# A change to a kernel

A Trainium2 kernel in raw Bass for eight cores. Each change is traced through the code before it is run; then its result is given, and at the end why.

## The inputs

The reference program's inputs, by name, type and shape, before any split over the cores:

~~~text
x: float32 [2, 1024, 256]
cond_1024: float32 [2, 256]
L0_cond_wi: float32 [256, 256]
L0_cond_ni: float32 [256]
L0_cond_wf: float32 [256, 256]
L0_cond_nf: float32 [256]
L0_cond_wg: float32 [256, 256]
L0_cond_ng: float32 [256]
L0_cond_wo: float32 [256, 256]
L0_cond_no_: float32 [256]
L0_cond_gn: float32 [256]
L0_cond_wm1: float32 [2048, 256]
L0_cond_nm1: float32 [256]
L0_cond_wm2: float32 [256, 1024]
L0_cond_nm2: float32 [1024]
L0_cond_wa0: float32 [256, 256]
L0_cond_na0: float32 [256]
L0_cond_wa1: float32 [1792, 256]
L0_cond_na1: float32 [256]
L0_cond_wa2: float32 [256, 896]
L0_cond_na2: float32 [896]
L0_cond_wa3: float32 [1536, 256]
L0_cond_ba3: float32 [1536]
L0_cond_na3: float32 [256]
L0_cond_wr: float32 [1536]
L0_cond_wa4: float32 [1536, 1536]
L0_cond_ba4: float32 [1536]
L0_cond_na4: float32 [1536]
L1_cond_Wqkv: float32 [256, 768]
L1_cond_bqkv: float32 [768]
L1_cond_Wproj: float32 [256, 256]
L1_cond_bproj: float32 [256]
L1_cond_W1: float32 [256, 1024]
L1_cond_b1: float32 [1024]
L1_cond_W2: float32 [1024, 256]
L1_cond_b2: float32 [256]
L1_cond_Wt: float32 [256, 1536]
L1_cond_bt: float32 [1536]
L1_cond_g1: float32 [256]
L1_cond_be1: float32 [256]
L1_cond_g2: float32 [256]
L1_cond_be2: float32 [256]
L2_cond_g1: float32 [256]
L2_cond_w_ada1: float32 [512, 256]
L2_cond_b_ada1: float32 [512]
L2_cond_w_qkv: float32 [768, 256]
L2_cond_b_qkv: float32 [768]
L2_cond_w_proj: float32 [256, 256]
L2_cond_b_proj: float32 [256]
L2_cond_g2: float32 [256]
L2_cond_w_ada2: float32 [512, 256]
L2_cond_b_ada2: float32 [512]
L2_cond_w_fc1: float32 [1024, 256]
L2_cond_b_fc1: float32 [1024]
L2_cond_w_fc2: float32 [256, 1024]
L2_cond_b_fc2: float32 [256]
L3_cond_norm1_w: float32 [256]
L3_cond_film1_w: float32 [256, 512]
L3_cond_film1_b: float32 [512]
L3_cond_q_w: float32 [256, 256]
L3_cond_q_b: float32 [256]
L3_cond_k_w: float32 [256, 256]
L3_cond_k_b: float32 [256]
L3_cond_v_w: float32 [256, 256]
L3_cond_v_b: float32 [256]
L3_cond_proj_w: float32 [256, 256]
L3_cond_proj_b: float32 [256]
L3_cond_norm2_w: float32 [256]
L3_cond_film2_w: float32 [256, 512]
L3_cond_film2_b: float32 [512]
L3_cond_mlp_w1: float32 [256, 1024]
L3_cond_mlp_b1: float32 [1024]
L3_cond_mlp_w2: float32 [1024, 256]
L3_cond_mlp_b2: float32 [256]
~~~

## The kernel

This version passes the check below. Parts that the changes do not touch are left out, as marked.

~~~python
from contextlib import ExitStack
import numpy as np
import concourse.bass as bass
from concourse import mybir
F32 = mybir.dt.float32
BF16 = mybir.dt.bfloat16
ACT = mybir.ActivationFunctionType
ALU = mybir.AluOpType
AX = mybir.AxisListType
NCORES, BATCHES = 8, 2
GROUP = NCORES // BATCHES
P = 128
B, L, D = 1, 1024, 256
# ... lines 14 to 17 left out
TB = L // P
# ... lines 19 to 23 left out
H, HD = 16, 16
HG = 4
NG = B * H // HG
OUT6 = 6 * D
ADA_H = 64 * ((int(D * 4.0 * 2 / 3) + 255) // 64)
BANK = 512
# ... lines 30 to 64 left out
STACKS = 3
# ... lines 66 to 73 left out
        self.sem, self.base = sem, 0
    def upto(self, n):
        return self.sem, self.base + n
class Counts:
# ... lines 78 to 84 left out
    def close(self, **reached):
        for n, k in reached.items():
            self._all[n].base += k
class Chain:
    def __init__(self, count):
        self.sem, self.n = count.sem, 0
# ... lines 91 to 110 left out
    def bf16(self, *shape):
        return self._take(shape, BF16)
# ... lines 113 to 126 left out
def condition(nc, m, S, io):
# ... lines 128 to 150 left out
    KO = OUT6 // P
    col, col_tmp, ada_cols, cst = a.f32(KO), a.f32(KO), a.f32(3, KO), a.f32(16)
# ... lines 153 to 181 left out
    def steps(tag, *names):
# ... lines 183 to 209 left out
    with nc.Block() as block:
# ... lines 211 to 274 left out
        def _(act):
# ... lines 276 to 279 left out
            def weight_scaling(i, known):
                w, t = part(SMALL[i])
                act.wait_ge(*scales.upto(known))
                nc.scalar.activation(w, w, ACT.Copy, scale=wscale[:, i:i + 1]).then_inc(scaled.sem, 1)
# ... lines 284 to 288 left out
            def big_scaling(i):
                act.wait_ge(*scales.upto(4))
                nc.scalar.activation(big[i], big[i], ACT.Copy, scale=wscale[:, 4:5]).then_inc(scaled.sem, 1)
# ... lines 292 to 295 left out
            def ints(tag):
                k = ADA_IN_OUT[tag][0]
                begin(act, tag, "ints")
                nc.scalar.activation(xT_u[:, 0:k // P, :], m.ps[:, TURN:TURN + k // P * B].rearrange("p (k b) -> p k b", b=B),
                                     ACT.Copy, bias=-MAGIC).then_inc(row_step.sem, 1)
# ... lines 301 to 320 left out
            nc.scalar.activation(m.cond_ints, m.ps[:, C_TURN:C_TURN + KD], ACT.Copy, bias=-MAGIC).then_inc(cols_ready.sem, 1)
# ... lines 322 to 339 left out
            for name in W0_SCALED:
                i = names0.index(name)
                raw = layer_w[i][0] if name != "up" else w_small[:, pool_part.stop:W0["up"][0] + W0["up"][1]]
                nc.scalar.activation(raw, raw, ACT.Copy, scale=w_scale[:, i:i + 1]).then_inc(w_scaled.sem, 1)
# ... lines 344 to 428 left out
        def _(dve):
# ... lines 430 to 455 left out
            def before_product(tag):
# ... lines 457 to 464 left out
                nc.vector.tensor_reduce(st[0:B, 3:4], x, AX.X, ALU.max, apply_absolute_value=True).then_inc(row_step.sem, 1)
# ... lines 466 to 484 left out
            def column_squares(tag):
                begin(dve, tag, "squares")
                link(nc.vector.tensor_tensor(col_tmp, col, col, ALU.mult))
                nc.vector.tensor_reduce(cst[:, 0:1], col_tmp, AX.X, ALU.add).then_inc(row_step.sem, 1)
# ... lines 489 to 610 left out
    S.close(rows_in=16, w_absum=len(absum_parts), w_sums_mm=1, w_scales=1, w_scaled=len(W0))
class LaterParams:
    PARTS = [("Wt", 0), ("Wt", 1), ("Wt", 2), ("film1", 0), ("film2", 0), ("ada1", 0), ("ada2", 0)]
    def __init__(self, nc, m, S, io, a):
# ... lines 615 to 618 left out
        two = lambda ap: ap.rearrange("b (i d) -> b i d", i=2)
# ... lines 620 to 700 left out
    def read_row(self, act, j, bank):
        name = self.PARTS[j][0]
        act.wait_ge(*self.mm.upto(j + 1))
        scale = self.small[0:B, 5 + int(name[-1]):6 + int(name[-1])] if name.startswith("ada") else 1.0
        for h, (to, plus) in enumerate(self.targets(j)):
# ... lines 706 to 734 left out
    def close(self, S):
        S.close(params_out=16)
# ... lines 737 to 760 left out
def hgrn_gates(nc, m, S, g, io):
# ... lines 762 to 773 left out
    FILLS = [("rows", n) for n in range(6)] + [("row", j) for j in range(BESIDE)] + [("sums", 0)]
# ... lines 775 to 778 left out
    def wait_free(eng, x):
        n = slot_of[x] - 2
        if n >= 0:
            what, j = FILLS[n]
            eng.wait_ge(*{"rows": ints_ready, "row": later.read, "sums": later.scales}[what].upto(j + 1))
    w3 = m.w[:, 0:3 * KD * D].rearrange("p (w k n) -> p w k n", w=3, k=KD)
    norm = [m.srow[:, w * D:(w + 1) * D] for w in range(3)]
    with nc.Block() as block:
# ... lines 787 to 863 left out
        def _(pe):
            def turn(c):
# ... lines 866 to 902 left out
        def _(act):
# ... lines 904 to 915 left out
            for c in range(CH):
                for w, func, out in ((0, ACT.Silu, g.i), (2, ACT.Silu, g.g), (1, ACT.Sigmoid, g.f)):
                    for t in range(CT):
                        act.wait_ge(*gates_mm.upto(CT * c + (t if w < 2 else t // 2 * 2 + 1) + 1))
                        at = t * BANK + w * D if w < 2 else CT * BANK + t * D
                        nc.scalar.activation(out[:, c * CT + t, :], m.ps[:, at:at + D], func,
                                             scale=dq[:, c, w, t:t + 1]).then_inc(gates_read.sem, 1)
# ... lines 923 to 927 left out
    S.close(var_ready=CH, rstd_ready=CH, quant_ready=3 * CH, turned=6 * CH, ints_ready=6 * CH, gates_mm=T,
            gates_read=3 * T, film_ready=CH, weighted=2 * CH)
    return later
def hgrn_scan(nc, m, S, g, later):
    chan_mm, chan_ready, scanned, back_mm, normed, var_ready, rstd_ready = S(
# ... lines 933 to 952 left out
    with nc.Block() as block:
# ... lines 954 to 957 left out
        def _(dve):
# ... lines 959 to 970 left out
            for c in range(CH):
# ... lines 972 to 992 left out
                last.then_inc(normed.sem, 1)
                dve.wait_ge(*normed.upto(c + 1))
# ... lines 995 to 1042 left out
        def _(pe):
# ... lines 1044 to 1053 left out
            def to_tokens(c):
                pe.wait_ge(*scanned.upto(KD * (c + 1)))
                if c:
                    pe.wait_ge(*normed.upto(c))
# ... lines 1058 to 1073 left out
        def _(act):
            def channels(c):
                if c >= 2:
                    act.wait_ge(*scanned.upto(KD * (c - 1)))
                for k in range(KD):
                    for j, dst in enumerate((fT, iT)):
                        act.wait_ge(*chan_mm.upto(4 * c + 2 * k + j + 1))
                        nc.scalar.activation(dst[:, c % 2, k, :], m.ps[:, j * BANK:(j + 1) * BANK],
                                             ACT.Copy).then_inc(chan_ready.sem, 1)
# ... lines 1083 to 1091 left out
    S.close(chan_mm=4 * CH, chan_ready=4 * CH, scanned=KD * CH, back_mm=CH, normed=CH, var_ready=2 * CH,
            rstd_ready=2 * CH, quant_ready=CH, turned=2 * CH, ints_ready=2 * CH, out_mm=T, out_ready=T - CT, added=CH - 1)
# ... lines 1094 to 1100 left out
        bank = (6 + k) * BANK
# ... lines 1102 to 1121 left out
def rows_read(nc, m, act, att, c, out_mm, out_ready, added, dq=None):
    if c >= 2:
        act.wait_ge(*added.upto(c - 1))
    for t in range(CT):
        act.wait_ge(*out_mm.upto(CT * c + t // 2 * 2 + 2))
        at = 2 * BANK + t * D
        scale = 1.0 if dq is None else dq[:, c % 2, t:t + 1]
        nc.scalar.activation(att[:, c % 2, t, :], m.ps[:, at:at + D], ACT.Copy, scale=scale).then_inc(out_ready.sem, 1)
# ... lines 1130 to 1156 left out
def ternary_mlp(nc, m, S, io, layer):
# ... lines 1158 to 1193 left out
    fills = {}
    def add_fill(x):
        fills[x] = 2 * len(fills)
# ... lines 1197 to 1211 left out
    with nc.Block() as block:
# ... lines 1213 to 1216 left out
        def _(dve):
# ... lines 1218 to 1232 left out
            def row_film(c):
# ... lines 1234 to 1239 left out
                scale, shift = m.param(b, scale_row), m.param(b, shift_row)
# ... lines 1241 to 1275 left out
            def hidden_row(i):
                c, t, p = i // CT, i % CT, i % 2
                scale = dq[:, c % 2, t:t + 1]
# ... lines 1279 to 1352 left out
        def _(pool):
# ... lines 1354 to 1372 left out
            def shift_rows(c):
                rows = u[:, c % 2, :, :]
                pool.wait_ge(*film_ready.upto(c))
                pool.tensor_tensor(rows, rows, over_tiles(m.param(c * CT // TB, shift_row)), ALU.add).then_inc(weighted.sem, 1)
# ... lines 1377 to 1417 left out
        def _(pe):
# ... lines 1419 to 1434 left out
            def up(i, part):
                c, t = i // CT, i % CT
                if t == 0 and part == 0:
                    pe.wait_ge(*ints_ready.upto(fills["rows", c] + KD))
# ... lines 1439 to 1449 left out
            def down(i):
                pe.wait_ge(*ints_ready.upto(fills["hidden", i] + 2))
# ... lines 1452 to 1472 left out
        def _(act):
            def read_bank(dst, n, done, upto):
                act.wait_ge(*done.upto(upto))
                bank = (4 + n % 2) * BANK
                nc.scalar.activation(dst, m.ps[:, bank:bank + BANK], ACT.Copy, bias=-MAGIC).then_inc(ints_ready.sem, 1)
# ... lines 1478 to 1495 left out
            def activate(i):
                c, t, p = i // CT, i % CT, i % 2
                if gated:
# ... lines 1499 to 1501 left out
                    nc.scalar.activation(pre[:, p, :], m.ps[:, 0:2 * BANK], ACT.Silu,
                                         scale=dq[:, c % 2, t:t + 1]).then_inc(gate_ready.sem, 1)
# ... lines 1504 to 1516 left out
            def read_out(i):
# ... lines 1518 to 1521 left out
                nc.scalar.activation(att[:, i % 4, :], m.ps[:, at:at + D], ACT.Copy, scale=hdq[:, i % SCALES, :]).then_inc(out_ready.sem, 1)
            def round_hidden(i):
                act.wait_ge(*hid_scale.upto(i + 1))
                nc.scalar.activation(hid_u[:, i % HIDDEN, :], hid_u[:, i % HIDDEN, :], ACT.Copy, bias=MAGIC,
                                     scale=hcq[:, i % 2, :]).then_inc(hid_quant.sem, 1)
            def high_weights():
                act.wait_ge(*raw_in.upto(16))
                nc.scalar.activation(qkv_high, qkv_raw, ACT.Copy).then_inc(w_high.sem, 1)
# ... lines 1530 to 1556 left out
    S.close(w_high=1, next_in_qkv=16, hid_scale=T, film_ready=CH - 1, row_ss=CT * n_norm, weighted=CH - 1, rstd2_ready=n_norm, var_ready=CH - 1, rstd_ready=CH - 1, quant_ready=CH - 1, turned=2 * CH,
            ints_ready=2 * CH + 2 * T, up_mm=n_up * T,
            gate_ready=T, hid_ready=T if gated else 0, hid_var=T if gated else 0, hid_rstd=T if gated else 0,
            hid_normed=T if gated else 0, hid_quant=T, hid_turned=2 * T, out_mm=T, out_ready=T, added=pool_rows, pre_ready=0 if gated else T,
            biased=0 if gated else CH)
# ... lines 1562 to 1568 left out
    S.close(stored=16)
def dense_rows(nc, m, dve, ch, c, p, hf, bn, mv, ve, rstd, var_ready, rstd_there, eps, scale, shift, centred, x=None):
# ... lines 1571 to 1609 left out
class FirstRows:
# ... lines 1611 to 1613 left out
        self.rows, self.dq = a.f32(1, CT, D), a.f32(2, CT)
# ... lines 1615 to 1676 left out
        link(nc.vector.tensor_reduce(am, self.weighted, AX.X, ALU.max, apply_absolute_value=True))
# ... lines 1678 to 1696 left out
    def close(self, S):
        S.close(**{f"{self.kind}_{n}": 1 for n in ("var", "rstd", "ready")})
        if self.layer == 0:
            S.close(**{f"{self.kind}_{n}": 1 for n in ("weighted", "rstd2", "quant")}, **{f"{self.kind}_squares": CT})
def high_part(nc, m, act, high, c, k, turned, high_ready, n=CW):
    act.wait_ge(*turned.upto(2 * c + k + 1))
    nc.scalar.activation(high[:, c % 2, k, 0:n], m.ps[:, (6 + k) * BANK:(6 + k) * BANK + n], ACT.Copy).then_inc(high_ready.sem, 1)
# ... lines 1704 to 1710 left out
        mm = nc.tensor.matmul(out, lhs, rhs, start=(j == 0), stop=(j == n - 1))
# ... lines 1712 to 1724 left out
def attention_rows(nc, m, S, io, layer):
# ... lines 1726 to 1755 left out
    with nc.Block() as block:
        @block.sync
        def _(sp):
# ... lines 1759 to 1769 left out
            sp.wait_ge(*stacks.preset.upto(2))
# ... lines 1771 to 1856 left out
        def _(act):
            def turned_rows(c):
# ... lines 1859 to 1864 left out
                for k in range(KD):
                    act.wait_ge(*turned.upto(2 * c + k + 1))
                    nc.scalar.activation(high[:, c % 2, k, :], m.ps[:, (6 + k) * BANK:(7 + k) * BANK], ACT.Copy,
                                         bias=-MAGIC).then_inc(high_ready.sem, 1)
            def scale_rows(c):
# ... lines 1870 to 1872 left out
                nc.scalar.activation(dq_row[:, c % 2, :], m.ps[:, 6 * BANK:7 * BANK], ACT.Copy).then_inc(dq_ready.sem, 1)
# ... lines 1874 to 1878 left out
            for c in range(CH):
                p = c % 2
                for n, i in enumerate(QK_ORDER):
# ... lines 1882 to 1893 left out
        def _(pe):
            def turn(c):
# ... lines 1896 to 1907 left out
            def qk_products(c):
                p = c % 2
                pe.wait_ge(*(low_ready if dense else high_ready).upto(2 * (c + 1)))
                for n, i in enumerate(QK_ORDER):
# ... lines 1912 to 1919 left out
                    if n == (1 if dense else 3) and c + 1 < CH:
                        turn(c + 1)
# ... lines 1922 to 1935 left out
            turn(0)
# ... lines 1937 to 1942 left out
    first.close(S)
    S.close(var_ready=CH - 1, rstd_ready=CH - 1, film_ready=CH - 1, turned=2 * CH, high_ready=2 * CH, low_ready=2 * CH if dense else 0, qk_mm=4 * CH,
            qk_high=4 * CH, qk_low=4 * CH, v_mm=2 * CH, v_ready=T, dq_mm=0 if dense else CH, dq_ready=0 if dense else CH,
            scaled=0 if dense else 4 * CH, qk_out0=32 * CH, qk_out1=32 * CH, cols_in=16 if layer == 1 else 0,
            rows_in=ROW_LOADS, film_in=16 * B)
SHIFT = 3 * HD
HALF_ROWS = P // 2
LOADS = 12
TWO_ONES = float(np.array([0x3F803F80], np.uint32).view(np.float32)[0])
AHEAD = TB // CT * (B - 1)
SLOTS = 3
HALF = L // 2
# ... lines 1955 to 1961 stand in the diff
FOLDED = FOLD_BATCHES[-1].stop
FIRST_UNITS = 2 * (HG * TQ - FOLDED)
EARLY_UNITS = FIRST_UNITS + 5
WARM_TURN, WARM_UNIT, WARM_KEYS, WARM_END = 44, 2, 12, 10
CATCH_UP, AHEAD_UNITS = 5, 12
FOLDS = 5
FIRST_FILLS = ("unit", "pair", "unit", "pair", "unit", "unit", "pair", "unit", "pair", "unit", "pair", "unit", "pair", "unit", "unit", "pair",
               "unit", "pair", "unit", "pair", "unit", "pair")
FIRST_MAXIMA = ("unit",) * 7 + (0, "unit", 0, "unit", 0, "unit", 0, "unit", 0, 1, "unit", 1, 2, 1, 2, 1, 2, 1, 2, 2)
def place(h):
    i = h // 2
    return i // (H // HG), i % (H // HG), h % 2
class Stacks:
    def __init__(self, m, S, io):
        a = Arena(m.arena)
        a.at = 2 * T * D
        self.q, self.k = a.bf16(STACKS, HG // 2, L), a.bf16(STACKS, HG // 2, L)
        self.key_words = m.arena[:, 2 * T * D + STACK_WORDS // 2:2 * T * D + STACK_WORDS]
        self.arrived = S(*(f"stack_in{i}" for i in range(STACKS)))
        self.preset, self.first_in = S("preset", "first_in")
        self.io = io
    def load(self, sp, i):
        b, hg, _ = place(2 * i)
        cols = slice(b * L, (b + 1) * L)
        self._queries(sp, i % STACKS, hg, slice(0, L), cols, self.arrived[i % STACKS])
        self._keys(sp, i % STACKS, hg, slice(0, L), cols, self.arrived[i % STACKS])
# ... lines 1988 to 1993 left out
    def _rows(self, half, blk, hg, odd, cols):
        rows = self.io["qk"][half, blk + hg // 2, 64 * (hg % 2):64 * (hg % 2) + 64, cols]
        return rows.rearrange("(j two p) n -> two p j n", two=2, p=HD)[odd]
    def _queries(self, sp, s, hg, to, cols, arrived):
        for odd in range(2):
            for r, half in enumerate((0, 0, 1)):
                at = HALF_ROWS * odd + r * HD
                sp.dma_start(self.q[at:at + HD, s, :, to], self._rows(half, 0, hg, odd, cols)).then_inc(arrived.sem, 16)
    def _keys(self, sp, s, hg, to, cols, arrived):
        for odd in range(2):
            for r, half in enumerate((0, 1, 0)):
                at = HALF_ROWS * odd + r * HD
                sp.dma_start(self.k[at:at + HD, s, :, to], self._rows(half, 2, hg, odd, cols)).then_inc(arrived.sem, 16)
    def clear(self, pool):
        for odd in range(2):
            pool.memset(self.key_words[HALF_ROWS * odd + 32:HALF_ROWS * (odd + 1), :], TWO_ONES).then_inc(self.preset.sem, 1)
# ... lines 2010 to 2017 stand in the diff
    high_pieces = [(name, WL[name][0] + at, BANK) for name in LATER for at in range(0, WL[name][1], BANK)] if layer == 1 else []
    later_in = dict(zip(LATER, S(*(f"next_in_{n}" for n in LATER))))
    stacks = Stacks(m, S, io)
    stack_in, q_st, k_st = stacks.arrived, stacks.q, stacks.k
    a = Arena(m.arena)
    v = a.f32(T, D)
    o_rows = a.f32(T, D)
    a.at += STACK_WORDS
    v_st = a.f32(2, TB, HG, 32)
# ... lines 2027 to 2032 stand in the diff
    rec = a.f32(2, TQ, HG)
    assert a.at <= RAW_AT + WL["proj"][0]
    m.o = o_rows
# ... lines 2036 to 2058 stand in the diff
                fills[step].append(("turn", NH - 1))
        done = max(done, upto)
        if step % TB == OUT_STEP and step > TB:
# ... lines 2062 to 2067 stand in the diff
    slot_of = {x: n for n, x in enumerate(ring)}
    def rows_of(h):
        return 16 * (HG * (h // 2) + 2 if h % 2 == 0 else HG * (h // 2 + 1))
    def loaded(s, n):
        return 16 * (LOADS * n - (0 if s else LOADS // 2))
    def shift_row(j):
        return slice(HALF_ROWS * (j % 2) + SHIFT, HALF_ROWS * (j % 2) + SHIFT + 1)
    RING = (0, 1, 7)
    PV_BANK = 6 * BANK
    def ring_bank(x):
        return RING[slot_of[x] % len(RING)] * BANK
    with nc.Block() as block:
        @block.sync
        def _(sp):
            def load_maxima(h):
                s, q = h // 2 % STACKS, h % 2
                sp.wait_ge(*max_read.upto(h + 1))
                if h == 0:
                    for odd in range(2):
                        sp.dma_start(q_st[shift_row(odd), 0, :, 0:HALF], first_max_t[odd:HG:2, :]).then_inc(row_in[0].sem, 16)
                for j in range(HG if h else 0):
                    sp.dma_start(q_st[shift_row(j), s, j // 2, q * HALF:(q + 1) * HALF],
                                 max_t[j * TQ:(j + 1) * TQ, q, :]).then_inc(row_in[q].sem, 16)
            stacks.load_first_queries(sp, 1)
            stacks.load(sp, 1)
            for h in range(NH):
                load_maxima(h)
                i = h // 2 + 2
                if h % 2 == 0 and i < NG:
# ... lines 2097 to 2103 stand in the diff
            pool.memset(v_st, 0.0).then_inc(ones_set.sem, 1)
            pool.wait_ge(*ones_set.upto(1))
            pool.memset(v_st[:, :, :, :, HD:HD + 1], 1.0).then_inc(ones_set.sem, 1)
            pool.wait_ge(*ones_set.upto(2))
            for i in range(NG):
                if i == 2:
                    add_output_bias(pool, m, layer)
                if i == 3:
                    if layer == 1:
# ... lines 2113 to 2115 left out
                if i >= 2:
                    pool.wait_ge(*pv_mm.upto(2 * TB * (i - 1)))
                for t in range(TB):
                    ins = pool.tensor_copy(v_st[:, i % 2, t, :, 0:HD],
                                           v[:, b * TB + t, hg * HG * HD:(hg + 1) * HG * HD].rearrange("p (j d) -> p j d", j=HG))
                    if t < TB - 1:
                        m.pool_chain.mark(ins)
                ins.then_inc(v_copied.sem, 1)
        @block.tensor
        def _(pe):
            def fill(x):
                n, bank = slot_of[x], ring_bank(x)
                if n >= len(RING):
                    what, j = ring[n - len(RING)]
                    pe.wait_ge(*{"unit": maxed, "turn": max_read, "out": normed}[what].upto(j + 1))
                if x[0] == "out":
                    turn_outputs(x[1], bank)
                    return
                if x[0] == "turn":
                    pe.wait_ge(*neg_ready.upto(x[1] + 1))
                    if x[1] == 0:
                        for t in range(TQ):
                            mm = nc.tensor.transpose(m.ps[0:HG, bank + t * P:bank + (t + 1) * P], neg[:, 0, t::TQ], m.ident[:, :])
                        mm.then_inc(max_turned.sem, 1)
                        return
                    nc.tensor.transpose(m.ps[0:HG * TQ, bank:bank + P], neg[:, x[1] % 2, :], m.ident[:, :]).then_inc(max_turned.sem, 1)
                    return
                h, col, half = unit_at(x[1])
                i = h // 2
                if h == 1 and x[1] == last_of(0):
                    pe.wait_ge(*stack_in[0].upto(16 * LOADS // 2))
                if h and h % 2 == 0 and x[1] == last_of(h - 1):
                    pe.wait_ge(*stack_in[i % STACKS].upto(loaded(i % STACKS, i // STACKS + 1)))
                row_scores(h, col, half, bank).then_inc(s_mm.sem, 1)
            def row_scores(h, col, half, bank):
                s, j, q = h // 2 % STACKS, col // TQ, TQ * (h % 2) + col % TQ
                rows = slice(HALF_ROWS * (j % 2), HALF_ROWS * (j % 2) + SHIFT)
                return nc.tensor.matmul(m.ps[:, bank:bank + BANK], q_st[rows, s, j // 2, q * P:(q + 1) * P],
                                        k_st[rows, s, j // 2, half * BANK:(half + 1) * BANK], start=True, stop=True)
            def folded_pair(col):
                if col >= 2:
                    pe.wait_ge(*pair_read.upto(col - 1))
                for half in range(2):
                    mm = row_scores(0, col, half, (2 + 2 * (col % 2) + half) * BANK)
                mm.then_inc(pair_mm.sem, 1)
            def key_scores(step, r):
                h, t = step // TB, step % TB
# ... lines 2163 to 2176 stand in the diff
                    if h % 2 == 0:
# ... lines 2178 to 2184 stand in the diff
                mm.then_inc(pv_mm.sem, 1)
            def turn_outputs(h, bank):
                pe.wait_ge(*ot_ready.upto(h + 1))
                for t in range(TQ):
                    at = bank + t * P
                    mm = nc.tensor.transpose(m.ps[:, at:at + P], o_t[:, h % 2, t * P:(t + 1) * P], m.ident[:, :])
                mm.then_inc(o_turned.sem, 1)
            pe.wait_ge(*stacks.first_in.upto(16 * 3 * LOADS // 2))
            tiles, col = list(early), 0
            for what in FIRST_FILLS:
                if what == "pair":
                    folded_pair(col)
                    col += 1
                else:
                    fill(tiles.pop(0))
            for x in tiles:
                if x[0] == "turn":
# ... lines 2202 to 2205 left out
            pe.wait_ge(*pair_read.upto(FOLDED))
            for step in range(steps):
                tiles = fills_of(step)
                for what in STEP_ORDER:
                    if what == "tile":
                        if tiles:
                            fill(tiles.pop(0))
                    elif what == "values":
                        if step:
# ... lines 2215 to 2220 stand in the diff
            keep_warm(nc, m, 2, WARM_END)
            fill(("out", NH - 1))
        @block.vector
        def _(dve):
            def tile_max(x):
                if x[0] != "unit":
                    return
                u = x[1]
                h, col, half = unit_at(u)
                bank = ring_bank(x)
                dve.wait_ge(*s_mm.upto(u + 1))
                nc.vector.tensor_reduce(maxes[:, h % 2, col, half:half + 1], m.ps[:, bank:bank + BANK], AX.X, ALU.max).then_inc(maxed.sem, 1)
                if u == units - 1:
                    negate(h)
                elif h >= 2 and u == last_of(h - 1):
                    negate(h - 1)
            def fold(batch, n):
                cols = FOLD_BATCHES[batch]
                if n == 0:
                    dve.wait_ge(*pair_read.upto(cols.stop))
                else:
                    dve.wait_ge(*folded[batch].upto(n))
                rows, width = copied[:, cols.start:cols.stop, :], L >> n + 1
                if n == FOLDS - 1:
                    nc.vector.tensor_reduce(maxes[:, 0, cols.start:cols.stop, :], rows[:, :, 0:2 * width].rearrange("p c (s n) -> p c s n", s=2),
                                            AX.X, ALU.max).then_inc(folded[batch].sem, 1)
# ... lines 2247 to 2254 stand in the diff
                if h >= 2:
                    dve.wait_ge(*max_turned.upto(h - 1))
                nc.vector.tensor_reduce(neg[:, h % 2, :], maxes[:, h % 2, :, :], AX.X, ALU.max, negate=True).then_inc(neg_ready.sem, 1)
            def normalize(h):
                b, hg, q = place(h)
                dve.wait_ge(*o_turned.upto(h + 1))
                bank = ring_bank(("out", h))
                src = m.ps[:, bank:bank + BANK].rearrange("p (t j d) -> p t j d", t=TQ, j=HG)
                ch.link(dve, nc.vector.reciprocal(rec[:, q, :, :], src[:, :, :, HD]))
                tile = b * TB + q * TQ
                dst = o_rows[:, tile:tile + TQ, hg * HG * HD:(hg + 1) * HG * HD].rearrange("p t (j d) -> p t j d", j=HG)
                nc.vector.tensor_tensor(dst, src[:, :, :, 0:HD], rec[:, q, :, :].unsqueeze(3).to_broadcast([P, TQ, HG, HD]),
                                        ALU.mult).then_inc(normed.sem, 1)
            tiles, folds = list(early), [0] * len(FOLD_BATCHES)
            for what in FIRST_MAXIMA:
                if what == "unit":
                    tile_max(tiles.pop(0))
                else:
                    fold(what, folds[what])
                    folds[what] += 1
            negate(0)
            for x in tiles:
                tile_max(x)
# ... lines 2278 to 2285 stand in the diff
                    for c in range(AHEAD):
                        ch.mark(quantize_outputs(nc, m, dve, c))
            normalize(NH - 1)
        @block.scalar
# ... lines 2290 to 2300 stand in the diff
                    act.wait_ge(*o_turned.upto(h - 1))
                nc.scalar.activation(o_t[:, h % 2, :], m.ps[:, PV_BANK:PV_BANK + HALF], ACT.Copy).then_inc(ot_ready.sem, 1)
            def read_maxima(h):
                act.wait_ge(*max_turned.upto(h + 1))
                if h >= 2:
                    act.wait_ge(*row_in[h % 2].upto(rows_of(h - 2)))
                bank = ring_bank(("turn", h))
                if h == 0:
                    nc.scalar.activation(first_max_t[0:HG, :], m.ps[0:HG, bank:bank + HALF], ACT.Copy).then_inc(max_read.sem, 1)
                    return
                nc.scalar.activation(max_t[0:HG * TQ, h % 2, :], m.ps[0:HG * TQ, bank:bank + P], ACT.Copy).then_inc(max_read.sem, 1)
            def high_piece(i):
                name, at, n = high_pieces[i]
                act.wait_ge(*later_in[name].upto(16))
                nc.scalar.activation(m.w[:, at:at + n], raw_weights(m)[:, at:at + n], ACT.Copy).then_inc(w_high.sem, 1)
            for col in range(FOLDED):
                if col == FOLDED // 2 - 1:
                    act.wait_ge(*qk_out1.upto(0))
                act.wait_ge(*pair_mm.upto(col + 1))
                bank = (2 + 2 * (col % 2)) * BANK
                nc.scalar.activation(copied[:, col, :], m.ps[:, bank:bank + L], ACT.Copy).then_inc(pair_read.sem, 1)
            for x in early:
                if x[0] == "turn":
# ... lines 2324 to 2329 stand in the diff
                if step % TB == 0 and step:
                    read_outputs(step // TB - 1)
                if 0 <= step - TB < len(high_pieces):
# ... lines 2333 to 2340 stand in the diff
def quantize_outputs(nc, m, dve, c):
    mark, link = m.dve_chain.mark, lambda i: m.dve_chain.link(dve, i)
    o, u = m.o[:, c * CT:(c + 1) * CT, :], m.v[:, c * CT:(c + 1) * CT, :]
    am, scale, dq = (m.out_scales[:, i, c, :] for i in range(3))
    link(nc.vector.tensor_reduce(am, o, AX.X, ALU.max, apply_absolute_value=True))
    mark(nc.vector.tensor_scalar(dq, am, 1e-5, m.wmean[:, 1:2], ALU.max, ALU.mult))
    link(nc.vector.tensor_scalar(am, am, 1e-5, 1.0 / 127, ALU.max, ALU.mult))
    link(nc.vector.reciprocal(scale, am))
    for t in range(CT):
        last = nc.vector.tensor_scalar(u[:, t, :], o[:, t, :], scale[:, t:t + 1], MAGIC, ALU.mult, ALU.add)
# ... lines 2351 to 2353 left out
def projection(nc, m, S, layer):
# ... lines 2355 to 2366 left out
    with nc.Block() as block:
        @block.vector
        def _(dve):
# ... lines 2370 to 2378 left out
            def pair_of(c, half):
                t = c * CT + 2 * half
                at = out_bank(c, 2 * half)
                return slice(t, t + 2), m.ps[:, at:at + 2 * D].rearrange("p (t d) -> p t d", t=2)
            def products(c):
                for half in range(CT // 2):
                    tiles, out = pair_of(c, half)
                    dve.wait_ge(*out_mm.upto(CT * c + 2 * half + 2))
                    if dense:
                        nc.vector.tensor_tensor(product[:, tiles, :], out, over_tiles(m.param(0, 2), 2), ALU.mult).then_inc(scaled_out.sem, 1)
                    else:
                        for t in range(2):
                            x = m.X[:, tiles.start + t, :]
                            ch.mark(nc.vector.scalar_tensor_tensor(x, out[:, t, :], m.out_scales[:, 2, c, 2 * half + t:2 * half + t + 1], x,
                                                                   ALU.mult, ALU.add))
            def sums(c):
                for half in range(CT // 2):
                    tiles, _ = pair_of(c, half)
                    dve.wait_ge(*scaled_out.upto(CT // 2 * c + half + 1))
# ... lines 2398 to 2416 left out
        def _(act):
# ... lines 2418 to 2425 left out
            for t in range(0 if dense else CT, 0 if dense else T):
                act.wait_ge(*out_mm.upto(t // 2 * 2 + 2))
                at = out_bank(t // CT, t % CT)
                done = nc.scalar.activation(product[:, t, :], m.ps[:, at:at + D], ACT.Copy,
                                            scale=m.out_scales[:, 2, t // CT, t % CT:t % CT + 1])
# ... lines 2431 to 2433 left out
        def _(pe):
            def turn(c):
# ... lines 2436 to 2446 left out
            if dense:
                turn(0)
            for c in range(CH):
                if not dense:
                    keep_warm(nc, m, 0, 10 if c else 30)
                    turn(c)
# ... lines 2453 to 2464 left out
    S.close(turned=2 * CH, high_ready=2 * CH, low_ready=2 * CH if dense else 0, quant_ready=0 if dense else CH - AHEAD, out_mm=T, scaled_out=(T if dense else T - CT) // 2)
def dense_mlp(nc, m, S, io, layer):
# ... lines 2467 to 2485 left out
        eps, rows, gate, bias = 1e-5, (4, 5), 6, lambda b: m.param(b, 7)
    else:
        at = VECS["L3_mlp_b2"][0] - VECS[LAYER_ROWS[3][0]][0]
        eps, rows, gate, bias = 1e-6, (2, 3), None, lambda b: m.srow[:, at:at + D]
# ... lines 2490 to 2497 left out
    with nc.Block() as block:
# ... lines 2499 to 2569 left out
        def _(pool):
# ... lines 2571 to 2578 left out
            for c in range(CH + 1):
                if 1 <= c < CH:
                    row_roots(pool, m, c, ve, rstd, var_ready.upto(c), rstd_ready)
                if c:
# ... lines 2583 to 2585 left out
                    pool.tensor_tensor(x, x, over_tiles(bias((c - 1) * CT // TB)), ALU.add).then_inc(biased.sem, 1)
# ... lines 2587 to 2593 left out
        def _(pe):
            def turn(c):
# ... lines 2596 to 2628 left out
        def _(act):
# ... lines 2630 to 2649 left out
            def weight_scaling(which):
                act.wait_ge(*w_scales.upto(1))
                for i in which:
                    nc.scalar.activation(raw_parts[i], raw_parts[i], ACT.Copy, scale=wscale[:, i:i + 1]).then_inc(w_scaled.sem, 1)
# ... lines 2654 to 2663 left out
    S.close(var_ready=CH - 1, rstd_ready=CH - 1, film_ready=CH - 1, turned=2 * CH, high_ready=2 * CH, low_ready=2 * CH, up_mm=KH * CH,
            gelu_ready=KH * CH, hid_high=KH * CH, hid_low=KH * CH, out_mm=T, out_ready=T - CT, gated=CT, biased=CH)
    if prepares:
        S.close(w_absum=n_w, w_sums_mm=1, w_scales=1, w_scaled=n_w, **{f"next_in_{n}": 16 for n in WL})
def wide_rows(nc, m, S, io):
# ... lines 2669 to 2696 left out
    def width(c):
# ... lines 2698 to 2702 left out
    with nc.Block() as block:
# ... lines 2704 to 2771 left out
        def _(act):
            def weight_high(name):
                act.wait_ge(*raw_in[name].upto(16))
                nc.scalar.activation(part(name), raw_part(name), ACT.Copy).then_inc(w_high.sem, 1)
# ... lines 2776 to 2793 left out
        def _(pe):
            def turn(c):
# ... lines 2796 to 2827 left out
    S.close(var_ready=CH, rstd_ready=CH, film_ready=CH, turned=KD * n, high_ready=KD * n, low_ready=KD * n, qk_mm=KD * n,
            qk_high=KD * n, qk_low=KD * n, v_mm=2 * CH, v_ready=CT // 2 * CH, v_halved=CH - 1, rows_in=ROW_LOADS, film_in=16 * B, w_high=len(LATER),
            **{f"next_in_{n}": 16 for n in LATER})
def wide_attention(nc, m, S, layer):
    scores_mm, neg_ready, exped, p_turned, p_high, p_low, pv_mm, normed = S(
# ... lines 2833 to 2842 left out
    scale = D ** -0.5
    ch = m.dve_chain
    PAIRS = ((0, 0), (0, 1), (1, 0))
    with nc.Block() as block:
# ... lines 2847 to 2855 left out
        def _(pe):
            def scores(g):
                if g >= 2:
                    pe.wait_ge(*exped.upto(g - 1))
# ... lines 2860 to 2865 left out
            def turn(g):
                pe.wait_ge(*exped.upto(g + 1))
# ... lines 2868 to 2873 left out
            def values(g):
# ... lines 2875 to 2877 left out
                if g >= 2:
                    pe.wait_ge(*normed.upto(g - 1))
                at = (6 + g % 2) * BANK
                pairs = [((high, low)[i][:, g % 2, t, :], m.v_halves[l][:, t, :]) for t in range(TB) for i, l in PAIRS]
                split_products(nc, m.ps[:, at:at + D], pairs).then_inc(pv_mm.sem, 1)
# ... lines 2883 to 2892 left out
        def _(dve):
            def row_max(g):
                dve.wait_ge(*scores_mm.upto(g + 1))
                if g >= 2:
                    dve.wait_ge(*exped.upto(g - 1))
                ch.link(dve, nc.vector.tensor_reduce(neg[:, g % 2, :], m.ps[:, 2 * (g % 2) * BANK:2 * (g % 2 + 1) * BANK], AX.X, ALU.max,
                                                     negate=True))
                nc.vector.tensor_scalar(neg[:, g % 2, :], neg[:, g % 2, :], scale, None, ALU.mult).then_inc(neg_ready.sem, 1)
# ... lines 2901 to 2904 left out
            def normalize(g):
                ch.link(dve, nc.vector.reciprocal(rec[:, g % 2, :], total[:, g % 4, :]))
                dve.wait_ge(*pv_mm.upto(g + 1))
                at = (6 + g % 2) * BANK
                nc.vector.tensor_scalar(m.o[:, g, :], m.ps[:, at:at + D], rec[:, g % 2, :], None, ALU.mult).then_inc(normed.sem, 1)
# ... lines 2910 to 2918 left out
        def _(act):
            def exp(g):
                act.wait_ge(*neg_ready.upto(g + 1))
                if g >= 2:
                    act.wait_ge(*p_turned.upto(g - 1))
                if g >= 4:
                    act.wait_ge(*normed.upto(g - 3))
                nc.scalar.activation(prob[:, g % 2, :], m.ps[:, 2 * (g % 2) * BANK:2 * (g % 2 + 1) * BANK], ACT.Exp, scale=scale,
                                     bias=neg[:, g % 2, :], accum_out=total[:, g % 4, :]).then_inc(exped.sem, 1)
            def high_of(g):
                act.wait_ge(*p_turned.upto(g + 1))
                if g >= 2:
                    act.wait_ge(*pv_mm.upto(g - 1))
                nc.scalar.activation(high[:, g % 2, :, :].rearrange("p t n -> p (t n)"), m.ps[:, 4 * BANK:6 * BANK],
                                     ACT.Copy).then_inc(p_high.sem, 1)
# ... lines 2934 to 2938 left out
    S.close(scores_mm=OT, neg_ready=OT, exped=OT, p_turned=OT, p_high=OT, p_low=OT, pv_mm=OT, normed=OT, v_halved=2)
# ... lines 2940 to 2975 left out
    S.close(turned=KD, high_ready=KD, low_ready=KD, out_mm=1)
# ... lines 2977 to 2995 left out
        bank = j % UP_BANKS * BANK
# ... lines 2997 to 3051 left out
    S.close(turned=KD, high_ready=KD, low_ready=KD, up_mm=KH, gelu_ready=KH, hid_high=KH, hid_low=KH, out_mm=OT, biased=1)
# ... lines 3053 to 3057 left out
        m.X = sb("X", [P, T, D])
# ... lines 3059 to 3077 left out
        m.arena = sb("arena", [P, ARENA])
        m.ps = ctx.enter_context(nc.psum_tensor("ps", [P, 8 * BANK], F32))
        m.param = lambda b, i: m.prow[:, (b * PMAX + i) * D:(b * PMAX + i + 1) * D]
        S = Counts(nc, ctx)
# ... lines 3082 to 3153 left out
~~~

## The check

Each version is built for the chip and then run in the instruction-level simulator with its race detector on. The run must end, and the outputs must be finite and agree with the reference within bounds. A version can fail by a data race, a semaphore race, a deadlock, NaN or inf, wrong values, a read of memory that it has not written, or a refusal by the build. The simulator fills memory that was never written with NaN and refuses most reads of bytes that still belong to an earlier tile.

## Change 1, to the kernel above

~~~diff
--- before.py
+++ after.py
@@ -1955,7 +1955,8 @@
 NH = 2 * NG
 TQ = HALF // P
 UNITS = HG * TQ * 2
-STEP_UNITS = UNITS // TB
+COPIED = (13, 14, 15)
+HALF_UNITS = UNITS - 2 * len(COPIED)
 STEP_ORDER = (("keys", 0), "tile", ("keys", 1), "tile", "values", "tile", "tile")
 OUT_STEP = 2
 FOLD_BATCHES = (range(0, 4), range(4, 8), range(8, 10))
@@ -2010,8 +2011,8 @@
 def attention(nc, m, S, io, layer):
     s_mm, maxed, neg_ready, max_turned, max_read = S("s_mm", "maxed", "neg_ready", "max_turned", "max_read")
     row_in = S(*(f"row_in{i}" for i in range(2)))
-    st_mm, exped, pv_mm, ot_ready, o_turned, normed, v_copied, ones_set = S(
-        "st_mm", "exped", "pv_mm", "ot_ready", "o_turned", "normed", "v_copied", "ones_set")
+    slot_mm, slot_read, late_folded, pv_mm, ot_ready, o_turned, normed, v_copied, ones_set = S(
+        "slot_mm", "slot_read", "late_folded", "pv_mm", "ot_ready", "o_turned", "normed", "v_copied", "ones_set")
     w_high, = S("w_high")
     pair_mm, pair_read, qk_out1 = S("pair_mm", "pair_read", "qk_out1")
     folded = S(*(f"folded{i}" for i in range(len(FOLD_BATCHES))))
@@ -2027,6 +2028,7 @@
     prob_at = a.at
     prob = a.f32(SLOTS, HG, HALF)
     copied = m.arena[:, prob_at:prob_at + FOLDED * L // 2].bitcast(BF16).rearrange("p (c n) -> p c n", c=FOLDED)
+    later_copied = a.bf16(2, len(COPIED), L)
     o_t = a.f32(2, HALF)
     maxes, neg = a.f32(2, UNITS // 2, 2), a.f32(2, UNITS // 2)
     max_t, first_max_t = a.bf16(2, P), a.bf16(HALF)
@@ -2036,23 +2038,25 @@
     scale = HD ** -0.5
     ch = m.dve_chain
     steps = NH * TB
-    units = FIRST_UNITS + (NH - 1) * UNITS
+    units = FIRST_UNITS + (NH - 1) * HALF_UNITS
+    pairs_of = [(2 * jj * TQ + q, (2 * jj + 1) * TQ + q) for jj in range(HG // 2) for q in range(TQ)]
+    order = [(col, half) for two in pairs_of for half in range(2) for col in two if col not in COPIED]
     def unit_at(u):
         if u < FIRST_UNITS:
             return 0, FOLDED + u // 2, u % 2
-        h, n = divmod(u - FIRST_UNITS, UNITS)
-        return h + 1, n // 2, n % 2
+        h, n = divmod(u - FIRST_UNITS, HALF_UNITS)
+        return (h + 1, *order[n])
     def last_of(h):
-        return FIRST_UNITS + h * UNITS
+        return FIRST_UNITS + h * HALF_UNITS
     fills = {step: [] for step in range(-1, steps)}
     done = 0
     for step in fills:
         upto = EARLY_UNITS + int(CATCH_UP * (step + 1))
         if step >= 0:
-            upto = min(upto, FIRST_UNITS + STEP_UNITS * (step + 1) + AHEAD_UNITS, units)
+            upto = min(upto, FIRST_UNITS + HALF_UNITS * (step + 1) // TB + AHEAD_UNITS, units)
         for u in range(done, upto):
             fills[step].append(("unit", u))
-            h, n = divmod(u - FIRST_UNITS, UNITS)
+            h, n = divmod(u - FIRST_UNITS, HALF_UNITS)
             if u >= FIRST_UNITS and n == 1:
                 fills[step].append(("turn", h))
             if u == units - 1:
@@ -2062,6 +2066,21 @@
             fills[step].append(("out", step // TB - 1))
     assert done == units
     early = list(fills[-1])
+    first_step = [0] + [max(0, next(step for step in fills if ("unit", last_of(h - 1)) in fills[step])) for h in range(1, NH)]
+    end_step = first_step[1:] + [next(step for step in fills if ("turn", NH - 1) in fills[step])]
+    copies, fold_of = {}, {}
+    for h in range(1, NH):
+        apart = (end_step[h] - first_step[h]) // (len(COPIED) + 1)
+        copies.update({first_step[h] + apart * i: (h, i) for i in range(len(COPIED))})
+        fold_of[end_step[h] - 1] = h
+        assert apart and first_step[h] + apart * len(COPIED) < end_step[h]
+    assert len(copies) == (NH - 1) * len(COPIED)
+    slots = []
+    for step in range(steps):
+        slots += [("exp", step, 0), ("exp", step, 1)] + ([("copy", *copies[step])] if step in copies else [])
+    number = {x: n for n, x in enumerate(slots)}
+    def slot_bank(x):
+        return (2 + 2 * (number[x] % 2)) * BANK
     def fills_of(step):
         return list(fills[step])
     ring = [x for step in range(-1, steps) for x in fills_of(step)] + [("out", NH - 1)]
@@ -2097,7 +2116,7 @@
                     if h == 0:
                         sp.wait_ge(*qk_out1.upto(0))
                     if i >= STACKS:
-                        sp.wait_ge(*st_mm.upto(4 * TB * (i - STACKS + 1)))
+                        sp.wait_ge(*slot_mm.upto(number["exp", 2 * TB * (i - STACKS + 1) - 1, 1] + 1))
                     stacks.load(sp, i)
         @block.gpsimd
         def _(pool):
@@ -2163,14 +2182,22 @@
                 s, q = h // 2 % STACKS, h % 2
                 if t == 0 and r == 0:
                     pe.wait_ge(*row_in[q].upto(rows_of(h)))
-                if step:
-                    pe.wait_ge(*exped.upto(2 * (step - 1) + r + 1))
+                slot = number["exp", step, r]
+                if slot >= 2:
+                    pe.wait_ge(*slot_read.upto(slot - 1))
                 for j in (2 * r, 2 * r + 1):
-                    bank = (2 + j) * BANK
+                    bank = slot_bank(("exp", step, r)) + j % 2 * BANK
                     rows = slice(HALF_ROWS * (j % 2), HALF_ROWS * (j % 2) + SHIFT + 1)
                     mm = nc.tensor.matmul(m.ps[:, bank:bank + BANK], k_st[rows, s, r, t * P:(t + 1) * P],
                                           q_st[rows, s, r, q * HALF:(q + 1) * HALF], start=True, stop=True)
-                mm.then_inc(st_mm.sem, 1)
+                mm.then_inc(slot_mm.sem, 1)
+            def copied_scores(step):
+                h, i = copies[step]
+                slot = number["copy", h, i]
+                pe.wait_ge(*slot_read.upto(slot - 1))
+                for half in range(2):
+                    mm = row_scores(h, COPIED[i], half, slot_bank(("copy", h, i)) + half * BANK)
+                mm.then_inc(slot_mm.sem, 1)
             def values(step):
                 h, t = step // TB, step % TB
                 if t == 0:
@@ -2178,7 +2205,7 @@
                         pe.wait_ge(*v_copied.upto(h // 2 + 1))
                     if h:
                         pe.wait_ge(*ot_ready.upto(h))
-                pe.wait_ge(*exped.upto(2 * step + 2))
+                pe.wait_ge(*slot_read.upto(number["exp", step, 1] + 1))
                 for j in range(HG):
                     mm = nc.tensor.matmul(m.ps[32 * j:32 * j + 32, PV_BANK:PV_BANK + HALF], v_st[:, h // 2 % 2, t, j, :],
                                           prob[:, step % SLOTS, j, :], start=(t == 0), stop=(t == TB - 1))
@@ -2215,6 +2242,8 @@
                             values(step - 1)
                     else:
                         key_scores(step, what[1])
+                        if what[1] and step in copies:
+                            copied_scores(step)
                 for x in tiles:
                     fill(x)
             values(steps - 1)
@@ -2247,8 +2276,23 @@
                 else:
                     nc.vector.tensor_tensor(rows[:, :, 0:width], rows[:, :, 0:width], rows[:, :, width:2 * width],
                                             ALU.max).then_inc(folded[batch].sem, 1)
+            def late_fold(h, n):
+                if n == 0:
+                    dve.wait_ge(*slot_read.upto(number["copy", h, len(COPIED) - 1] + 1))
+                else:
+                    dve.wait_ge(*late_folded.upto(FOLDS * (h - 1) + n))
+                rows, width = later_copied[:, h % 2], L >> n + 1
+                if n == FOLDS - 1:
+                    out = maxes[:, h % 2, COPIED[0]:COPIED[-1] + 1, :]
+                    nc.vector.tensor_reduce(out, rows[:, :, 0:2 * width].rearrange("p c (s n) -> p c s n", s=2), AX.X,
+                                            ALU.max).then_inc(late_folded.sem, 1)
+                else:
+                    nc.vector.tensor_tensor(rows[:, :, 0:width], rows[:, :, 0:width], rows[:, :, width:2 * width],
+                                            ALU.max).then_inc(late_folded.sem, 1)
             def negate(h):
                 dve.wait_ge(*maxed.upto(last_of(h)))
+                if h:
+                    dve.wait_ge(*late_folded.upto(FOLDS * h))
                 if h == 0:
                     for batch in folded:
                         dve.wait_ge(*batch.upto(FOLDS))
@@ -2278,8 +2322,13 @@
             for step in range(steps):
                 if step % TB == OUT_STEP + 1 and step > TB:
                     normalize(step // TB - 1)
+                upcoming = list(range(FOLDS)) if step in fold_of else []
                 for x in fills_of(step):
                     tile_max(x)
+                    if upcoming:
+                        late_fold(fold_of[step], upcoming.pop(0))
+                for n in upcoming:
+                    late_fold(fold_of[step], n)
                 if AHEAD and layer == 2 and step == steps - TB + OUT_STEP + 2:
                     dve.wait_ge(*normed.upto(NH // B))
                     dve.wait_ge(*v_copied.upto(NG // B))
@@ -2290,11 +2339,19 @@
         def _(act):
             def exps(step):
                 for r in range(2):
-                    act.wait_ge(*st_mm.upto(2 * step + r + 1))
+                    slot = ("exp", step, r)
+                    act.wait_ge(*slot_mm.upto(number[slot] + 1))
                     if step >= SLOTS and r == 0:
                         act.wait_ge(*pv_mm.upto(step - SLOTS + 1))
                     nc.scalar.activation(prob[:, step % SLOTS, 2 * r:2 * r + 2, :].rearrange("p j n -> p (j n)"),
-                                         m.ps[:, (2 + 2 * r) * BANK:(4 + 2 * r) * BANK], ACT.Exp, scale=scale).then_inc(exped.sem, 1)
+                                         m.ps[:, slot_bank(slot):slot_bank(slot) + L], ACT.Exp, scale=scale).then_inc(slot_read.sem, 1)
+            def copy_scores(step):
+                h, i = copies[step]
+                slot = ("copy", h, i)
+                act.wait_ge(*slot_mm.upto(number[slot] + 1))
+                if h >= 3 and i == 0:
+                    act.wait_ge(*late_folded.upto(FOLDS * (h - 2)))
+                nc.scalar.activation(later_copied[:, h % 2, i, :], m.ps[:, slot_bank(slot):slot_bank(slot) + L], ACT.Copy).then_inc(slot_read.sem, 1)
             def read_outputs(h):
                 act.wait_ge(*pv_mm.upto(TB * (h + 1)))
                 if h >= 2:
@@ -2324,6 +2381,8 @@
                     read_maxima(x[1])
             for step in range(steps):
                 exps(step)
+                if step in copies:
+                    copy_scores(step)
                 for x in fills_of(step):
                     if x[0] == "turn":
                         read_maxima(x[1])
@@ -2333,8 +2392,8 @@
                     high_piece(step - TB)
             read_outputs(NH - 1)
     loads = [len([i for i in range(NG) if i % STACKS == s]) for s in range(STACKS)]
-    S.close(s_mm=units, maxed=units, pair_mm=FOLDED, pair_read=FOLDED, **{f"folded{i}": FOLDS for i in range(len(FOLD_BATCHES))}, neg_ready=NH, max_turned=NH, max_read=NH, st_mm=2 * steps,
-            exped=2 * steps, pv_mm=steps, ot_ready=NH, o_turned=NH, normed=NH, v_copied=NG, preset=2, ones_set=2,
+    S.close(s_mm=units, maxed=units, pair_mm=FOLDED, pair_read=FOLDED, **{f"folded{i}": FOLDS for i in range(len(FOLD_BATCHES))}, neg_ready=NH, max_turned=NH, max_read=NH, slot_mm=len(slots),
+            slot_read=len(slots), late_folded=FOLDS * (NH - 1), pv_mm=steps, ot_ready=NH, o_turned=NH, normed=NH, v_copied=NG, preset=2, ones_set=2,
             row_in0=rows_of(NH - 2), row_in1=rows_of(NH - 1), w_high=len(high_pieces),
             **{f"next_in_{n}": 16 for n in LATER if layer == 1},
             first_in=16 * 3 * LOADS // 2, **{f"stack_in{s}": loaded(s, n) for s, n in enumerate(loads)})
~~~

### Trace

1. The diff, in order.
   - Constants: `COPIED = (13, 14, 15)` and `HALF_UNITS` replace `STEP_UNITS`.
   - Semaphores: `st_mm`/`exped` become `slot_mm`/`slot_read`, and `late_folded` is new.
   - Arena: `later_copied`, bf16 (2, 3, 1024).
   - `unit_at`, `last_of`, `order` and the `fills` schedule use 26 units per half.
   - New tables: `first_step`, `end_step`, `copies`, `fold_of`, `slots`, `number`, `slot_bank` (banks 2-3 or 4-5).
   - SP: the stack reload waits on `slot_mm`.
   - PE: `key_scores` uses slots, `copied_scores` is new, and `values` waits on `slot_read`.
   - DVE: `late_fold` is new, and `negate` gets another wait.
   - ACT: `exps` uses slots, `copy_scores` is new. `S.close` follows the new names.

2. Constants. H=16, HG=4 and B=1 give NG=4 and NH=8. TQ=4 gives UNITS=32 and HALF_UNITS=26. FOLDED=10 gives FIRST_UNITS=12 and EARLY_UNITS=17. There are 64 steps, and units = 12 + 7·26 = 194. `pairs_of` is (0,4), (1,5), (2,6), (3,7), (8,12), (9,13), (10,14), (11,15). Without columns 13 to 15, `order` keeps 13 columns by 2 halves, which is 26 entries and matches.

3. Fill schedule. Step -1 takes units 0 to 16. For step s, `upto` is min(17+5(s+1), 24+26(s+1)//8, 194): 22, 27, 32, 37, 40, 43, 46, 50 for s = 0 to 7. At s=3 both terms equal 37. At s=4 the second gives 40, so step 4 holds units 37, 38, 39 and then ("turn", 1), since unit 39 has n=1.

4. Tables. `last_of(0)`=12 lies in step -1, so `first_step[1]`=0. `last_of(1)`=38 lies in step 4, 64 in step 12, 90 in step 20. `first_step` is 0, 0, 4, 12, 20, 28, 36, 44, and unit 193 lies in step 52. For h=1, `apart`=1: copies at steps 0, 1, 2, fold at 3. For h=2, `apart`=2: copies at 4, 6, 8, fold at 11. For h=7: copies at 44, 46, 48, fold at 51. All 21 keys differ and the asserts on them hold.

5. Can the slot protocol overwrite an unread bank? Slots run exp 0, exp 1, copy 2, exp 3, exp 4, copy 5, and so on, 149 in all. PE waits `slot_read.upto(slot - 1)`, so slots 0 to slot-2 have been read, including the last one of the same parity. ACT reads in the same list order: `exps(step)`, then `copy_scores(step)`. Slot 2 needs one read, slot 148 needs 147. Slots 0 and 1 rest on `pe.wait_ge(*pair_read.upto(FOLDED))`. This closes.

6. Does `late_fold` read finished copies, and do its shapes fit? It waits for the copy with index 2, which on ACT's strict FIFO also covers the earlier two counted increments. Widths go 512, 256, 128, 64, and then the reduction takes 64 elements as 2 by 32 into `maxes[:, h % 2, 13:16, :]`, shape [P, 3, 2]. Each link waits on `late_folded` at 5(h-1)+n. The inputs are bf16 in SBUF, legal on VectorE.

7. Can `later_copied` be overwritten while DVE still folds? For h=3, `copy_scores` waits `late_folded.upto(5)`, the folds of h=1 made at step 3, and the copy falls at step 12. For h=7 it waits for 25, the folds of h=5. Closed.

8. Could DVE block PE for ever? At step 3 DVE waits for the copy of step 2, which PE and ACT issue before any step 3 work. `negate(1)` runs in step 4 after unit 38, and the folds of h=1 come in step 3. No cycle appears.

9. Does the SP reload overtake a copy? Group 3 goes into stack 0 after `number["exp", 15, 1] + 1` slots. The stack 0 copies for h=1 fall at steps 0 to 2, with lower slot numbers, and its last row unit, 37, is issued on PE at step 4, before that slot. Closed.

10. Who makes PE wait for the stack that `copied_scores` reads? `row_scores(h, ...)` reads `q_st` and `k_st` at `s = h // 2 % STACKS`. The row path's only wait on arrival is inside `fill`: `if h and h % 2 == 0 and x[1] == last_of(h - 1): pe.wait_ge(*stack_in[i % STACKS]...)`. For h=2 this belongs to unit 38. `copied_scores` itself waits only on `slot_read`.

11. Order on PE in step 4. `STEP_ORDER` is keys 0, tile, keys 1, tile, values, tile, tile, and the copy is issued straight after keys 1. The first tile popped is unit 37, which is h=1, n=25, with no stack wait. Then come keys 1 and `copied_scores(4)`, with `copies[4] = (2, 0)`. Only afterwards does the second tile, unit 38, wait for `stack_in[1]`. So the matmuls for column 13 of h=2 read stack 1 (rows 64 to 111, j//2=1) ahead of the wait.

12. Does another wait cover it? `stacks.load(sp, 1)` issues DMAs that increment `stack_in1`. PE has met `first_in`, `stack_in[0]`, `row_in`, `slot_read`, `maxed` and `pair_read`. `row_in[0]` counts later DMAs from the same SP queue, and the Trainium skill's DMA page states that completion is not FIFO per issuing engine, so a later count need not cover an earlier DMA on all its engines. No printed wait on ACT, DVE or Pool takes `stack_in`. Lines 2202 to 2205 are left out, but the stack wait for this head is printed in `fill`.

13. Other even halves. `upto` at step 19 is 24+65=89, so step 20 starts with unit 89 while unit 90 holds the wait for h=4; the copy for h=4 again goes first. At step 36 the first tile is 141 and 142 holds the wait for h=6, over a reloaded stack. For h=1 the wait at unit 12 falls in the early tiles, before step 0. For odd h above 1 the stack was awaited by the preceding half.

14. Space: `later_copied` adds 12 KiB per partition, checked by `assert a.at <= RAW_AT + WL["proj"][0]`; `RAW_AT` and `WL` are left out, so the total cannot be formed.

15. Weighing. Slots, folds and schedule hold. The copies at steps 4, 20 and 36 read stacks written by DMA before PE takes the arrival semaphore. This order is fixed in the program on every schedule, and the race detector should object to it at step 4, even if the data happens to have landed. The forecast is a data race between the DMA writes of stack 1 and the matmul reads in `copied_scores(4)`.

Verdict before the run: it fails with a data race (chance of passing: 12 in 100).

### Result

The version failed with a data race.

~~~text
RaceCondition: Single-core race (core 0)
READ(arena) without proper synchronization with prior op WRITE(arena) that updates stack_in1 to 160, but this READ only waited on stack_in1 >= 0. The prior op is SDMA packets on HWDGE queue of SP (qSPDynamicHW) engines 0,1,2,3,4,5,6,7,8,9,10,11,12,13,14,15 (#80 on engine 0).
Prior Instruction I-2408 :  SP DMACopy out=[dt.bfloat16@arena_set+4317184:[[67200, 16], [1024, 2], [1, 1024]]] in=[dt.bfloat16@qk_set+344064:[[1024, 16], [32768, 2], [1, 1024]]] queue=qSPDynamicHW mode=Copy oob_is_err=True cce_op=AluOpType.bypass single_packet=False ant_dge_precooked=True  update:S[stack_in1]+=16
Current Instruction I-2761 :  PE Matmult out=[dt.float32@ps_set+2048:[[4096, 128], [1, 512]]] in=[dt.bfloat16@arena_set+4318208:[[67200, 48], [1, 512]], dt.bfloat16@arena_set+4312192:[[67200, 48], [1, 128]]] start_tensor_calc=True stop_tensor_calc=True tile_size=(64, 128) tile_position=(64, 0) 
~~~

## Trying a fix

Steps 10 to 12 found this fault. Write I-2408 is the tenth of twelve `stack_in1` DMAs (160 of 192): keys, `odd` 1, `r` 0. Read I-2761 is column 13, half 0, of h=2 in slot 13, bank 4. Step 13's h=4 and h=6 need the wait too.

~~~diff
--- before.py
+++ after.py
@@ -2195,4 +2195,7 @@
                 h, i = copies[step]
                 slot = number["copy", h, i]
+                if h % 2 == 0 and i == 0:
+                    n = h // 2
+                    pe.wait_ge(*stack_in[n % STACKS].upto(loaded(n % STACKS, n // STACKS + 1)))
                 pe.wait_ge(*slot_read.upto(slot - 1))
                 for half in range(2):
~~~

PE now takes 192 on `stack_in1` and `stack_in2`, and 288 on `stack_in0`, before the first copies of h=2, 4 and 6. No deadlock appears: the loads depend on early work, and the reload for h=6 only on slots through step 15 and `max_read` 3, well before step 36. The later waits in `fill` stay harmless. Space and existing counts do not change. The remaining risk is a second fault hidden in the folds or in left-out lines. Chance of passing: 88 in 100.

The patched version passed the check.

The run confirms the added wait and shows no second fault in the simulator; the patched version was not run on a chip. It cures the fault: the arrival count now stands before the first copy of h=2, 4 and 6. `i == 0` suffices, since copies 1 and 2 follow on PE. Given up is only the chance to issue that copy before the stack has landed. The later waits in `fill` remain, now repeated; no other printed place needs mending.

## Why change 1 failed

In the passing kernel every row read of a half after the first went through `fill` in unit order, and `folded_pair` read only half 0, behind `first_in`. So the wait at `last_of(h - 1)` came before any row read of a new stack. The copies left that order.

The deciding rule comes from the Trainium skill's DMA page: only the full completion count says that data has landed. A chip could read stale keys here too. Whether it does depends on timing; not run.

The trace in hindsight. The forecast was right, and by the reported cause. Steps 10 and 11 decided it. Recounting confirms 194 units, 149 slots, first steps 0, 0, 4, 12, 20, 28, 36, 44, and unit 193 in step 52.

Step 10 is false in "The row path's only wait on arrival is inside `fill`", quoting one line. `fill` also has the `h == 1` wait on `stack_in[0]`, and `first_in` is waited before the first rows; step 12 counts both, and step 13 the first of them.

The repeats at steps 20 and 36 are not named by the message. The patched version has the wait there as well. Its pass supports the slot, fold and space steps in the simulator. Step 14's total and the unseen lines in step 12 stayed open.

To carry over. When a change moves some reads of a DMA-filled buffer out of the loop that carries the arrival wait, find in issue order which instruction first reads each new buffer, and check that the wait stands before that one.
